# Expert phase: narrow-tile activation transposes spread over two PSUM banks, and the narrow tile's output scaling given to one engine, with the output counters renumbered

A Trainium2 kernel in raw Bass, reviewed for correctness before it was run.

## The reference

~~~python
import numpy as np
import jax
import jax.numpy as jnp
def _softmax(x, axis=-1):
    return jax.nn.softmax(x, axis=axis)
def _gelu(x):
    return jax.nn.gelu(x, approximate=True)
def _silu(x):
    return jax.nn.silu(x)
def _sigmoid(x):
    return jax.nn.sigmoid(x)
def _layernorm(x, axis=-1, eps=1e-05):
    m = jnp.mean(x, axis=axis, keepdims=True)
    v = jnp.var(x, axis=axis, keepdims=True)
    return (x - m) / jnp.sqrt(v + eps)
def _scatter_add(tgt, idx, src, axis=0):
    return tgt.at[idx].add(src)
def _segment_sum(src, seg, n):
    return jax.ops.segment_sum(src, seg, n)
kernel_name = 'mk_prb_d1_jaxref_r4_c1c510'
def setup_inputs(seed: int=0):
    np.random.seed(seed)
    _w = jnp.asarray
    def _L0_attn_setup():
        import jax, jax.numpy as jnp
        import numpy as np
        EPS = 1e-12
        def _ln(x, g, b):
            m = x.mean(-1, keepdims=True)
            v = x.var(-1, keepdims=True)
            return (x - m) / jnp.sqrt(v + EPS) * g + b
        def _shift(x):
            return jnp.pad(x[:, :-1], ((0, 0), (1, 0), (0, 0)))
        key = jax.random.key(seed)
        ks = jax.random.split(key, 20)
        B, T, H = (4, 512, 512)
        I = 4 * H
        f32 = jnp.float32
        def gamma(k):
            return 1.0 + 0.1 * jax.random.normal(k, (H,), f32)
        def beta(k):
            return 0.1 * jax.random.normal(k, (H,), f32)
        def w(k, i, o):
            return 0.02 * jax.random.normal(k, (i, o), f32)
        return {'x': jax.random.normal(ks[0], (B, T, H), f32), 'ln1_g': gamma(ks[1]), 'ln1_b': beta(ks[2]), 'ln2_g': gamma(ks[3]), 'ln2_b': beta(ks[4]), 'tm_g': gamma(ks[5]), 'tm_b': beta(ks[6]), 'time_decay': -(0.2 + jax.random.uniform(ks[7], (H,), f32)), 'time_first': jax.random.uniform(ks[8], (H,), f32), 'Wk': w(ks[9], H, H), 'Wv': w(ks[10], H, H), 'Wr': w(ks[11], H, H), 'Wo': w(ks[12], H, H), 'bo': jnp.zeros((H,), f32), 'cm_g': gamma(ks[13]), 'cm_b': beta(ks[14]), 'Wck': w(ks[15], H, I), 'Wcv': w(ks[16], I, H), 'Wcr': w(ks[17], H, H)}
    _L0_attn_in = _L0_attn_setup()
    def _L0_ffn_setup():
        import jax, jax.numpy as jnp
        import numpy as np
        B, S, HID = (2, 512, 512)
        NUM_HEADS = 16
        HEAD_DIM = HID // NUM_HEADS
        NUM_EXPERTS = 8
        TOP_K = 2
        INTER = 1024
        EPS = 1e-05
        def _rmsnorm(x, w, eps=EPS):
            return x * jax.lax.rsqrt(jnp.mean(x * x, axis=-1, keepdims=True) + eps) * w
        def _moe(x_flat, Wr, Wg, Wu, Wd):
            T = x_flat.shape[0]
            logits = x_flat @ Wr.T
            top_logits, top_idx = jax.lax.top_k(logits, TOP_K)
            probs = jax.nn.softmax(top_logits, axis=-1)
            cw = jnp.zeros((T, NUM_EXPERTS), x_flat.dtype)
            cw = cw.at[jnp.arange(T)[:, None], top_idx].add(probs)
            hg = jnp.einsum('eih,th->eti', Wg, x_flat)
            hu = jnp.einsum('eih,th->eti', Wu, x_flat)
            y = jnp.einsum('ehi,eti->eth', Wd, jax.nn.silu(hg) * hu)
            return jnp.einsum('eth,te->th', y, cw)
        key = jax.random.key(seed)
        ks = jax.random.split(key, 12)
        sd_h = 1.0 / np.sqrt(HID)
        sd_i = 1.0 / np.sqrt(INTER)
        return {'x': jax.random.normal(ks[0], (B, S, HID), jnp.float32), 'Wq': jax.random.normal(ks[1], (HID, HID), jnp.float32) * sd_h, 'Wk': jax.random.normal(ks[2], (HID, HID), jnp.float32) * sd_h, 'Wv': jax.random.normal(ks[3], (HID, HID), jnp.float32) * sd_h, 'Wo': jax.random.normal(ks[4], (HID, HID), jnp.float32) * sd_h, 'w_ln1': jnp.ones((HID,), jnp.float32), 'w_ln2': jnp.ones((HID,), jnp.float32), 'Wr': jax.random.normal(ks[5], (NUM_EXPERTS, HID), jnp.float32) * sd_h, 'Wg': jax.random.normal(ks[6], (NUM_EXPERTS, INTER, HID), jnp.float32) * sd_h, 'Wu': jax.random.normal(ks[7], (NUM_EXPERTS, INTER, HID), jnp.float32) * sd_h, 'Wd': jax.random.normal(ks[8], (NUM_EXPERTS, HID, INTER), jnp.float32) * sd_i}
    _L0_ffn_in = _L0_ffn_setup()
    _d = {'L0_attn_x': _L0_attn_in['x'], 'L0_attn_ln1_g': _L0_attn_in['ln1_g'], 'L0_attn_ln1_b': _L0_attn_in['ln1_b'], 'L0_attn_ln2_g': _L0_attn_in['ln2_g'], 'L0_attn_ln2_b': _L0_attn_in['ln2_b'], 'L0_attn_tm_g': _L0_attn_in['tm_g'], 'L0_attn_tm_b': _L0_attn_in['tm_b'], 'L0_attn_time_decay': _L0_attn_in['time_decay'], 'L0_attn_time_first': _L0_attn_in['time_first'], 'L0_attn_Wk': _L0_attn_in['Wk'], 'L0_attn_Wv': _L0_attn_in['Wv'], 'L0_attn_Wr': _L0_attn_in['Wr'], 'L0_attn_Wo': _L0_attn_in['Wo'], 'L0_attn_bo': _L0_attn_in['bo'], 'L0_attn_cm_g': _L0_attn_in['cm_g'], 'L0_attn_cm_b': _L0_attn_in['cm_b'], 'L0_attn_Wck': _L0_attn_in['Wck'], 'L0_attn_Wcv': _L0_attn_in['Wcv'], 'L0_attn_Wcr': _L0_attn_in['Wcr'], 'L0_ffn_Wq': _L0_ffn_in['Wq'], 'L0_ffn_Wk': _L0_ffn_in['Wk'], 'L0_ffn_Wv': _L0_ffn_in['Wv'], 'L0_ffn_Wo': _L0_ffn_in['Wo'], 'L0_ffn_w_ln1': _L0_ffn_in['w_ln1'], 'L0_ffn_w_ln2': _L0_ffn_in['w_ln2'], 'L0_ffn_Wr': _L0_ffn_in['Wr'], 'L0_ffn_Wg': _L0_ffn_in['Wg'], 'L0_ffn_Wu': _L0_ffn_in['Wu'], 'L0_ffn_Wd': _L0_ffn_in['Wd']}
    _x0 = _d['L0_attn_x']
    _d['L0_attn_x'] = jax.random.normal(jax.random.fold_in(jax.random.key(seed), 1), (4, 512, 512), dtype=_x0.dtype)
    del _x0
    return _d
def reference(L0_attn_x, L0_attn_ln1_g, L0_attn_ln1_b, L0_attn_ln2_g, L0_attn_ln2_b, L0_attn_tm_g, L0_attn_tm_b, L0_attn_time_decay, L0_attn_time_first, L0_attn_Wk, L0_attn_Wv, L0_attn_Wr, L0_attn_Wo, L0_attn_bo, L0_attn_cm_g, L0_attn_cm_b, L0_attn_Wck, L0_attn_Wcv, L0_attn_Wcr, L0_ffn_Wq, L0_ffn_Wk, L0_ffn_Wv, L0_ffn_Wo, L0_ffn_w_ln1, L0_ffn_w_ln2, L0_ffn_Wr, L0_ffn_Wg, L0_ffn_Wu, L0_ffn_Wd):
    def _L0_attn_ref(x, ln1_g, ln1_b, ln2_g, ln2_b, tm_g, tm_b, time_decay, time_first, Wk, Wv, Wr, Wo, bo, cm_g, cm_b, Wck, Wcv, Wcr):
        import jax, jax.numpy as jnp
        import numpy as np
        EPS = 1e-12
        def _ln(x, g, b):
            m = x.mean(-1, keepdims=True)
            v = x.var(-1, keepdims=True)
            return (x - m) / jnp.sqrt(v + EPS) * g + b
        def _shift(x):
            return jnp.pad(x[:, :-1], ((0, 0), (1, 0), (0, 0)))
        B, T, H = x.shape
        x1 = _ln(x, ln1_g, ln1_b)
        xln = _ln(x1, tm_g, tm_b)
        xs = _shift(xln)
        mix = xln * time_first + xs * (1.0 - time_first)
        v = xln @ Wv
        r = jax.nn.sigmoid(mix @ Wr)
        dec = jnp.exp(time_decay[None, :] * (T - 1 - jnp.arange(T))[:, None])
        vmix = jnp.einsum('bth,th->bh', v, dec)[:, None, :]
        time_out = r * (vmix @ Wo + bo)
        x2 = x + time_out
        xc = _ln(_ln(x2, ln2_g, ln2_b), cm_g, cm_b)
        xcs = _shift(xc)
        kc = jnp.square(jax.nn.relu(xcs @ Wck))
        vc = kc @ Wcv
        rc = jax.nn.sigmoid(xc @ Wcr)
        return x2 + rc * vc
    def _L0_ffn_ref(x, Wq, Wk, Wv, Wo, w_ln1, w_ln2, Wr, Wg, Wu, Wd):
        import jax, jax.numpy as jnp
        import numpy as np
        B, S, HID = (2, 512, 512)
        NUM_HEADS = 16
        HEAD_DIM = HID // NUM_HEADS
        NUM_EXPERTS = 8
        TOP_K = 2
        INTER = 1024
        EPS = 1e-05
        def _rmsnorm(x, w, eps=EPS):
            return x * jax.lax.rsqrt(jnp.mean(x * x, axis=-1, keepdims=True) + eps) * w
        def _moe(x_flat, Wr, Wg, Wu, Wd):
            T = x_flat.shape[0]
            logits = x_flat @ Wr.T
            top_logits, top_idx = jax.lax.top_k(logits, TOP_K)
            probs = jax.nn.softmax(top_logits, axis=-1)
            cw = jnp.zeros((T, NUM_EXPERTS), x_flat.dtype)
            cw = cw.at[jnp.arange(T)[:, None], top_idx].add(probs)
            hg = jnp.einsum('eih,th->eti', Wg, x_flat)
            hu = jnp.einsum('eih,th->eti', Wu, x_flat)
            y = jnp.einsum('ehi,eti->eth', Wd, jax.nn.silu(hg) * hu)
            return jnp.einsum('eth,te->th', y, cw)
        b, s, hid = x.shape
        residual = x
        xn = _rmsnorm(x, w_ln1)
        q = (xn @ Wq.T).reshape(b, s, NUM_HEADS, HEAD_DIM)
        k = (xn @ Wk.T).reshape(b, s, NUM_HEADS, HEAD_DIM)
        v = (xn @ Wv.T).reshape(b, s, NUM_HEADS, HEAD_DIM)
        scale = 1.0 / np.sqrt(HEAD_DIM)
        attn = jnp.einsum('bqhd,bkhd->bhqk', q, k) * scale
        causal = jnp.tril(jnp.ones((s, s), bool))
        attn = jnp.where(causal[None, None], attn, -jnp.inf)
        attn = jax.nn.softmax(attn, axis=-1)
        h = jnp.einsum('bhqk,bkhd->bqhd', attn, v).reshape(b, s, hid)
        x = residual + h @ Wo.T
        residual = x
        xn = _rmsnorm(x, w_ln2)
        moe_out = _moe(xn.reshape(-1, hid), Wr, Wg, Wu, Wd).reshape(b, s, hid)
        return residual + moe_out
    x = L0_attn_x
    xn = _layernorm(x, axis=-1)
    x = x + _L0_attn_ref(xn, L0_attn_ln1_g, L0_attn_ln1_b, L0_attn_ln2_g, L0_attn_ln2_b, L0_attn_tm_g, L0_attn_tm_b, L0_attn_time_decay, L0_attn_time_first, L0_attn_Wk, L0_attn_Wv, L0_attn_Wr, L0_attn_Wo, L0_attn_bo, L0_attn_cm_g, L0_attn_cm_b, L0_attn_Wck, L0_attn_Wcv, L0_attn_Wcr) + _L0_ffn_ref(xn, L0_ffn_Wq, L0_ffn_Wk, L0_ffn_Wv, L0_ffn_Wo, L0_ffn_w_ln1, L0_ffn_w_ln2, L0_ffn_Wr, L0_ffn_Wg, L0_ffn_Wu, L0_ffn_Wd)
    return x
_drawn_inputs = setup_inputs
def setup_inputs(seed=0):
    import zlib
    import numpy as np
    out = dict(_drawn_inputs(seed))
    spreads = {'L0_attn_bo': (0.0, 0.494), 'L0_ffn_w_ln1': (1.0, 0.6), 'L0_ffn_w_ln2': (1.0, 0.6)}
    factors = {'L0_attn_ln1_g': 8.0,
     'L0_attn_ln1_b': 6.775,
     'L0_attn_ln2_g': 8.0,
     'L0_attn_ln2_b': 8.0,
     'L0_attn_tm_g': 8.0,
     'L0_attn_tm_b': 5.715,
     'L0_attn_time_decay': 4.97,
     'L0_attn_time_first': 8.0,
     'L0_attn_Wr': 6.826,
     'L0_attn_cm_g': 8.0,
     'L0_attn_cm_b': 8.0,
     'L0_attn_Wcr': 6.846}
    for name, (base, spread) in spreads.items():
        noise = np.random.default_rng([zlib.crc32(name.encode()), seed]).standard_normal(out[name].shape)
        drawn = base * np.exp(spread * noise) if base else spread * noise
        out[name] = jnp.asarray(drawn.astype(out[name].dtype))
    for name, factor in factors.items():
        out[name] = (out[name] * factor).astype(out[name].dtype)
    return out
~~~

## The kernel before

This version failed with a data race:

~~~text
PsumBankConflict: PSUM bank conflict (core 0): PE WRITE(bank5) and the earlier Activation READ(bank5) both use PSUM bank 5, partitions 0-31, and nothing orders them: the earlier instruction is Activation instruction #1176 and engine PE is only synchronized with Activation instructions through #1175. Two engines may not access one 2048-byte PSUM bank within the same 32-partition quadrant at the same time, reads included and whether or not their bytes overlap (here partitions 0-127 on Activation and 0-127 on PE): the bank is one single-ported RAM per partition and the hardware does not arbitrate. On trn2 the NEFF runs to completion and NRT reports TRAINIUM_NC_ERROR_TYPE_PSUM_COLLISION (NRT_EXEC_COMPLETED_WITH_ERR, code 1004), a colliding read can return corrupted data and a colliding Activation or DVE write is mostly dropped; measured for every pairing of a PE write, an Activation read or write and a DVE read or write in one block, clean across quadrants and across banks. Order the two with a semaphore wait, or put them on different banks. (neuron-cc's scheduler fences such pairs, in a pass concourse does not run; Tile serializes the accesses to each PSUM bank.)
Prior Instruction I-13315 : ACT Activation wait:S[ex_a_turned]>=R[Activation_tmp_13312] out=[dt.float32r@ex_a_hi_set:[[1024, 128], [256, 2], [1, 128]]] in=[dt.float32@bank5_set:[[512, 128], [1, 256]], 0, 1, 0] func=ActivationFunctionType.Copy  update:S[ex_narrow_hi_ready]++1
[cut]
~~~

Parts that the change does not touch are left out, as marked.

~~~python
from contextlib import ExitStack
import concourse.bass as bass
from concourse import mybir
F32 = mybir.dt.float32
F32R = mybir.dt.float32r
BF16 = mybir.dt.bfloat16
ALU = mybir.AluOpType
ACT = mybir.ActivationFunctionType
AX = mybir.AxisListType
P = 128
B, S, H = 4, 512, 512
TT = S // P
HC = H // P
HEADS, HD = 16, 32
E = 8
I_CM = 2048
I_MOE = 1024
CH = 256
CK = CH // P
CHUNKS_E = I_MOE // CH
T_ALL = B * TT
TILE = 256
TP = TILE // P
UNITS = (2 * B * S - E) // P + E
WIDES = 16
NARROWS = UNITS - TP * WIDES
TILES = WIDES + NARROWS
TURN_SUBS = 2 * TP + 1
MAX_UNITS = B * S // P
ROUTE = 2 * TT * E + 2 * TT
TOKENS = B * S
SUBS = (NARROWS + 1) * TURN_SUBS
I32 = mybir.dt.int32
NEG = -1.0e30
LN_EPS = 1e-5
LN12_EPS = 1e-12
RMS_EPS = 1e-5
QK_SCALE = HD ** -0.5
# ... lines 39 to 44 left out
def time_mix_phase(nc, psum, ident, d):
    MOMENTS, AFFINE = 2 * TT + 2, 2 * TT
    STATS_A = 3 * MOMENTS + AFFINE
    STATS_C = 2 * MOMENTS + AFFINE
    signals = []
    with ExitStack() as ctx:
        def sb(name, shape, dt=F32):
            return ctx.enter_context(nc.sbuf_tensor("tm_" + name, shape, dt))
        def sem(name):
            signals.append(nc.alloc_semaphore(name="tm_" + name))
            return signals[-1]
        with ExitStack() as shared:
            w_stage = shared.enter_context(nc.sbuf_tensor("tm_w_stage", [P, 3, HC * H], F32))
# ... lines 58 to 84 left out
        A, C = 0, 1
# ... lines 86 to 124 left out
        N_CONST = 6
        CONSTS = HC + 2
        R = TT + 1
# ... lines 128 to 177 left out
        def _(pool):
# ... lines 179 to 182 left out
            def inverse_root(chain, at):
                pool.wait_ge(stat[chain], at + 2 * TT + 1)
                pool.tensor_tensor(rstd[:, chain, :], var_eps[:, chain, :], minus_half[:, :],
                                   ALU.pow).then_inc(rstd_ready[chain], 1)
            def low(dst, src, hi, hi_ready, first, step, ready):
                for c in range(HC):
                    pool.wait_ge(hi_ready, first + step * (c + 1))
# ... lines 190 to 224 left out
        def _(act):
# ... lines 226 to 251 left out
            def high_mix(b):
                for c in range(HC):
                    act.wait_ge(mix_step, b * 2 * HC + 2 * c + 2)
                    act.activation(m_hi[:, c, :], mix[:, c, :], ACT.Copy).then_inc(m_hi_ready, 1)
            def gate_r(b, before):
                if before:
# ... lines 258 to 292 left out
            for n in range(3):
                act.activation(w_hi[:, n, :, :].rearrange("p k n -> p (k n)"), w_stage[:, n, :],
                               ACT.Copy).then_inc(w_hi_ready, 1)
            norm_x1(0)
            split_x(0)
# ... lines 298 to 306 left out
        def _(dve):
            def moments(chain, src, at, eps):
# ... lines 309 to 315 left out
                dve.tensor_scalar(var_eps[:, chain, :], mv[:, chain, :, 1], eps, None, ALU.add).then_inc(stat[chain], 1)
            def scales(chain, at, turn):
                dve.wait_ge(rstd_ready[chain], turn + 1)
                dve.scalar_tensor_tensor(nmr[:, chain, :], mv[:, chain, :, 0], -1.0, rstd[:, chain, :], ALU.mult,
                                         ALU.mult).then_inc(stat[chain], 1)
# ... lines 321 to 427 left out
        def _(pe):
            def turn(src, bank, done):
                for c in range(HC):
                    for j in range(TT):
# ... lines 432 to 446 left out
            def v(b):
                for m in range(HC):
                    for k in range(HC):
                        if m == 0:
                            pe.wait_ge(x_lo_ready, b * HC + k + 1)
                        if m == 0 and k == 0:
                            pe.wait_ge(x_split, b * 2 * HC + 2 * HC)
# ... lines 454 to 499 left out
class Router:
    MEMBER, SLOTS, DONE = 1, 38 + E, 50 + E
    MASKS, CONSTS = 5, 10
    def __init__(self, nc, ctx, routing):
        def sb(nm, shape, dt=F32):
            return ctx.enter_context(nc.sbuf_tensor("rt_" + nm, shape, dt))
# ... lines 506 to 553 left out
    def use(self, ctx, rank_bank, total_bank, raw):
        def sem(nm):
            return ctx.enter_context(self.nc.semaphore("rt_" + nm))
# ... lines 557 to 705 left out
def heads_phase(nc, psum, ident, ident_bf, causal, causal_t, routing, first_tile, route, d):
    N = B * HEADS
    LAG = 5
    SLOTS = 8
    SET = 4
    PAIRS = HEADS // 2
    PAIR = 2 * HD
    V_SLOTS = 3
    O_SLOTS = 6
    RAW = 6
    STACK = 3 * HD
    DEEP = 4
    CHUNKS = I_CM // (DEEP * P)
    STEPS = N + LAG + 2
    FIRST_PROJ = HEADS + LAG + 2
    V_HI_COLS, V_HI_STEP, V_HI_TILE = 7 * HD, 4 * HD, 3 * HD
    V_LO_COLS, V_LO_STEP, V_LO_TILE = 3 * HD, 2 * HD, HD
    S_PARTS = (((3, 0),), ((2, 0), (0, 3 * P)), ((1, 0),))
    T_PARTS = (((0, 0),), ((1, 0), (3, 3 * P)), ((2, 0),))
    T_COLS = (512, 512, 256)
    T_AT = {0: 0, 1: S, 3: S + 3 * P, 2: 2 * S}
    PT_COLS = sum(T_COLS)
# ... lines 728 to 786 left out
    PIECES = len(order)
# ... lines 788 to 809 left out
    TAIL = proj_at[B - 1]
# ... lines 811 to 814 left out
    with ExitStack() as ctx:
        def sb(name, shape, dt=F32):
            return ctx.enter_context(nc.sbuf_tensor("hd_" + name, shape, dt))
        def sem(name):
            return ctx.enter_context(nc.semaphore("hd_" + name))
# ... lines 820 to 824 left out
        with ExitStack() as same:
            p_full, o, relu, a = (same.enter_context(nc.sbuf_tensor("hd_" + n, shape, F32)) for n, shape in (
# ... lines 827 to 919 left out
        CONSTS = 6
        S_BANK, T_BANK = psum[0:2], psum[2:4]
# ... lines 922 to 932 left out
        def _(sp):
# ... lines 934 to 941 left out
            def load_v(p):
                b, half, c = pair_cols(p)
                cols = slice(c * P + half * PAIR, c * P + half * PAIR + PAIR)
                sp.dma_start(v_raw[:, p % 2, :, :], d["v"][b][:, :, cols]).then_inc(v_in[p % 2], 16)
            def load_mix(b):
                sp.dma_start(x_hi[:, :, x_cols].bitcast(F32), d["xc_hi"][b]).then_inc(x_in, 16)
# ... lines 948 to 1076 left out
        def _(act):
            def weight(w):
# ... lines 1079 to 1085 left out
                else:
# ... lines 1087 to 1089 left out
                    dst = down_hi[:, m, :]
                act.activation(dst, raw[:, w % RAW, :], ACT.Copy).then_inc(w_hi_ready, 1)
            def begin(k):
                kind, b, c, m = order[k]
# ... lines 1094 to 1110 left out
            def finish(k):
                kind, b, c, m = order[k]
                if kind == "up":
                    n = ups_before[k]
                    act.wait_ge(a_full, n + 1)
                    act.activation(a_hi[:, m, :], a[:, m, :], ACT.Copy).then_inc(a_hi_ready, 1)
                if k in square_at:
                    b, j = square_at[k]
# ... lines 1119 to 1146 left out
            def high_p(i):
                act.wait_ge(exp_ready, 3 * i + 3)
                act.activation(p_hi[:, i % 2, :], p_full[:, i % 2, :], ACT.Copy).then_inc(p_hi_ready, 1)
            def inverse_sums(p):
                act.wait_ge(heads_done, 2 * p + 2)
# ... lines 1152 to 1156 left out
            def high_v(p):
# ... lines 1158 to 1162 left out
                for place in range(2):
                    act.activation(v_hi[:, p % V_SLOTS, :, place * V_HI_STEP:place * V_HI_STEP + HD],
                                   v_raw[:, p % 2, :, place * HD:(place + 1) * HD], ACT.Copy).then_inc(v_hi_ready, 1)
            def high_o(p):
                b, half, c = pair_cols(p)
                q = b * HC + c
                act.wait_ge(o_ready, p + 1)
                act.activation(o_hi[:, q % O_SLOTS, :], o[:, q % O_SLOTS, :],
                               ACT.Copy).then_inc(o_hi_ready, 1)
            def max_row(t):
                act.wait_ge(max_turned, t + 1)
                if t:
                    act.wait_ge(max_in, 16 * t)
                act.activation(max_rows[:, :], misc_bank[0:SET, :], ACT.Copy, scale=-1.0).then_inc(max_rows_ready, 1)
                act.wait_ge(max_rows_ready, t + 1)
                if t >= 2:
# ... lines 1179 to 1533 left out
def experts_phase(nc, psum, ident, routing, first_tile, d):
    C = CHUNKS_E
    WU, WD = HC * CH, 2 * HC * CH
    WW = WD + CK * H
    TURNS = NARROWS
    WIDE_A, WIDE_B, NARROW = range(3)
    PER_TURN = 3 * C
    LAST = TILES * C - TURNS * PER_TURN
    JS = (TP, TP, 1)
    SUB_AT = (0, TP, 2 * TP)
    ADDED = 16 * TURN_SUBS
    ADDED_FIRST = ADDED
    TAKEN = 3
    table, experts = routing
    first_x, first_w, gain = first_tile
    with ExitStack() as ctx:
        def sb(nm, shape, dt=F32):
            return ctx.enter_context(nc.sbuf_tensor("ex_" + nm, shape, dt))
        def sem(nm):
            return ctx.enter_context(nc.semaphore("ex_" + nm))
# ... lines 1554 to 1561 left out
        a_hi = sb("a_hi", [P, 2, CK, TILE], F32R)
        a_lo = sb("a_lo", [P, 2, CK, TILE], F32R)
        y = sb("y", [P, TURN_SUBS, H])
        fetch_at = sb("fetch_at", [P, TURN_SUBS, 2], I32)
        add_at = sb("add_at", [P, TURN_SUBS, 2], I32)
        idle = sb("idle", [P, 2 + TURN_SUBS])
        spare = sb("spare", [P, 2])
# ... lines 1569 to 1575 left out
        x_hi_ready = sem("x_hi_ready")
        x_lo_ready = sem("x_lo_ready")
        up_done = sem("up_done")
        gate_ready = sem("gate_ready")
        a_full = sem("a_full")
        wide_hi_ready = sem("wide_hi_ready")
        wide_lo_ready = sem("wide_lo_ready")
        a_turned = sem("a_turned")
        narrow_hi_ready = sem("narrow_hi_ready")
        narrow_lo_ready = sem("narrow_lo_ready")
        down_done = sem("down_done")
        y_by_act = sem("y_by_act")
        y_by_dve = sem("y_by_dve")
        y_out = sem("y_out")
        fetch_at_ready = sem("fetch_at_ready")
        add_at_ready = sem("add_at_ready")
        filled = sem("filled")
        up_bank = psum[0:CK]
        turn_bank = psum[2:4]
        y_bank = (psum[4:6], psum[6:8], psum[4:5])
        a_bank = psum[5]
        UP_PARTS = (slice(0, WU), slice(WU, WD))
        DOWN = slice(WD, WW)
        rows_in = d["rows_in"].rearrange("b s h -> (b s) h")
        block = ctx.enter_context(nc.Block())
        class Chunk:
            def __init__(self, it, k):
                self.it, self.k = it, k
                turns, at = divmod(k, PER_TURN)
                self.pos, self.c = divmod(at, C)
                self.par = self.c % 2
                self.narrow = self.pos == NARROW
                self.first = it is None and k == 0
                base = 0 if it is None else it
                self.g = base * PER_TURN + k
                self.n = base * 3 + turns * 3 + self.pos
                self.turn = base + turns
                self.wides = base * (2 * C) + turns * (2 * C) + min(at, 2 * C)
                self.narrows = base * C + turns * C + max(at - 2 * C, 0)
            def next(self, by):
                return Chunk(self.it, self.k + by)
        def steps(it, count):
            for k in range(count):
                yield Chunk(it, k)
        def runs(chunk, count):
            return count == PER_TURN or chunk.k < count
        @block.sync
        def _(sp):
            def tile(n):
                e = sp.value_load(experts[0:1, bass.ds(n, 1)], min_val=0, max_val=E - 1)
                for c in range(C):
                    sp.wait_ge(wd_lo_ready, (n - 1) * C + c + 1)
                    sp.dma_start(stage[c][:, :], d["w_moe"][e * C + c]).then_inc(stage_in[c], 16)
# ... lines 1629 to 1636 left out
        def _(pool):
            def low(chunk):
                for m in range(CK):
                    pool.wait_ge(wide_hi_ready, chunk.wides * CK + m + 1)
                    pool.tensor_tensor(a_lo[:, chunk.par, m, :], a[:, m, :], a_hi[:, chunk.par, m, :].bitcast(F32),
                                       ALU.subtract).then_inc(wide_lo_ready, 1)
            def fetch(pos, turn, count):
                at = slice(SUB_AT[pos], SUB_AT[pos] + JS[pos])
                pool.tensor_copy(fetch_at[:, at, :],
                                 table[:, bass.ds(turn * TURN_SUBS + SUB_AT[pos], JS[pos]), :]).then_inc(fetch_at_ready, 1)
                pool.wait_ge(fetch_at_ready, count)
                pool.tensor_tensor(idle[:, 1:2], idle[:, 0:1], idle[:, 0:1], ALU.add)
                for j in range(JS[pos]):
                    pool.indirect_dma_start(
                        out=x_in[pos][:, j, :], out_offset=None, in_=rows_in,
                        in_offset=bass.IndirectOffsetOnAxis(ap=fetch_at[:, SUB_AT[pos] + j, 0:1], axis=0),
                        bounds_check=TOKENS - 1, oob_is_err=False).then_inc(x_loaded[pos], 16)
            def add_rows(chunk):
                pos = chunk.pos
                pool.wait_ge(y_by_act, chunk.n + 1 + TAKEN)
                pool.wait_ge(y_by_dve, chunk.n + 1 + TAKEN)
                pool.wait_ge(y_out, chunk.turn * ADDED + ADDED_FIRST + 16 * SUB_AT[pos])
                pool.tensor_tensor(idle[:, 1:2], idle[:, 0:1], idle[:, 0:1], ALU.add)
                for j in range(JS[pos]):
                    s = SUB_AT[pos] + j
                    pool.indirect_dma_start(
                        out=d["out"], out_offset=bass.IndirectOffsetOnAxis(ap=add_at[:, s, 0:1], axis=0),
                        in_=y[:, s, :], in_offset=None, compute_op=ALU.add).then_inc(y_out, 16)
            def take_places(chunk):
                pos = chunk.pos
                at = slice(SUB_AT[pos], SUB_AT[pos] + JS[pos])
                pool.tensor_copy(add_at[:, at, :],
                                 table[:, bass.ds(chunk.turn * TURN_SUBS + SUB_AT[pos], JS[pos]), :]).then_inc(add_at_ready, 1)
            def step(chunk, more):
                ahead = chunk.next(2)
                if runs(ahead, more) and not ahead.narrow:
                    low(ahead)
                if chunk.c == C - 1:
                    add_rows(chunk)
                    if runs(chunk.next(C), more):
                        take_places(chunk.next(1))
                    if more == PER_TURN:
                        fetch(chunk.pos, chunk.turn + 1, chunk.n + 3)
            pool.memset(x_in[WIDE_B][:, :, :], 0.0).then_inc(filled, 1)
            pool.memset(x_in[NARROW][:, :, :], 0.0).then_inc(filled, 1)
# ... lines 1682 to 1687 left out
            take_places(Chunk(None, 0))
            low(Chunk(None, 0))
            low(Chunk(None, 1))
            with pool.Fori(0, TURNS) as it:
                for chunk in steps(it, PER_TURN):
# ... lines 1693 to 1699 left out
        def _(act):
            def split_up(chunk):
                act.wait_ge(stage_in[chunk.c], (chunk.n + (1 if chunk.c else 0)) * 16)
                for part in UP_PARTS:
                    act.activation(w_hi[:, chunk.par, part], stage[chunk.c][:, part], ACT.Copy).then_inc(wu_hi_ready, 1)
            def split_down(chunk):
                act.activation(w_hi[:, chunk.par, DOWN], stage[chunk.c][:, DOWN], ACT.Copy).then_inc(wd_hi_ready, 1)
            def split_x(pos, n):
                act.wait_ge(x_turned, n + 1)
                width = JS[pos] * P
                for k in range(HC):
                    at = k * width % 512
                    act.activation(x_hi[pos][:, k, :], turn_bank[k * width // 512][:, at:at + width], ACT.Copy,
                                   scale=gain[:, V_W2, k:k + 1]).then_inc(x_hi_ready, 1)
            def gates(chunk):
                if chunk.narrow:
                    act.wait_ge(up_done, chunk.g * CK + CK)
                    act.activation(gate[:, chunk.par, :], up_bank[chunk.par][:, 0:TILE], ACT.Silu).then_inc(gate_ready, CK)
                    return
                for m in range(CK):
                    act.wait_ge(up_done, chunk.g * CK + m + 1)
                    act.activation(gate[:, m, :], up_bank[m][:, 0:TILE], ACT.Silu).then_inc(gate_ready, 1)
            def high_wide(chunk):
                for m in range(CK):
                    act.wait_ge(a_full, chunk.g * CK + m + 1)
                    act.activation(a_hi[:, chunk.par, m, :], a[:, m, :], ACT.Copy).then_inc(wide_hi_ready, 1)
            def high_narrow(chunk):
                act.wait_ge(a_turned, chunk.narrows + 1)
                at = chunk.par * TILE
                act.activation(a_hi[:, chunk.par, :, 0:P],
                               a_bank[:, at:at + TILE].rearrange("p (m t) -> p m t", m=CK),
                               ACT.Copy).then_inc(narrow_hi_ready, 1)
            def output(chunk):
                pos = chunk.pos
                act.wait_ge(down_done, chunk.g + 1)
                act.wait_ge(add_at_ready, chunk.n + 1)
                act.wait_ge(y_out, chunk.turn * ADDED + (32, 64, 80)[pos])
                cols = slice(0, H // 2 if chunk.narrow else H)
                s = SUB_AT[pos]
                act.activation(y[:, s, cols], y_bank[pos][0][:, cols], ACT.Copy,
                               scale=add_at[:, s, 1:2].bitcast(F32)).then_inc(y_by_act, 1)
            def step(chunk, more):
                if runs(chunk.next(3), more):
                    act.wait_ge(up_done, (chunk.g + 2) * CK)
                    split_up(chunk.next(3))
                if runs(chunk.next(2), more):
                    gates(chunk.next(2))
                if runs(chunk.next(1), more) and chunk.next(1).narrow:
                    high_narrow(chunk.next(1))
                if runs(chunk.next(2), more):
                    act.wait_ge(down_done, chunk.g + 1)
                    if not chunk.next(2).narrow:
                        high_wide(chunk.next(2))
                    split_down(chunk.next(2))
                if chunk.c == C - 1:
# ... lines 1755 to 1764 left out
            for part in UP_PARTS:
                act.activation(w_hi[:, 0, part], stage[0][:, part], ACT.Copy).then_inc(wu_hi_ready, 1)
            split_x(WIDE_A, 0)
            act.wait_ge(stage_in[1], 16)
            for part in UP_PARTS:
                act.activation(w_hi[:, 1, part], stage[1][:, part], ACT.Copy).then_inc(wu_hi_ready, 1)
            split_down(first[0])
            gates(first[0])
            high_wide(first[0])
            act.wait_ge(stage_in[2], 16)
            for part in UP_PARTS:
                act.activation(w_hi[:, 0, part], stage[2][:, part], ACT.Copy).then_inc(wu_hi_ready, 1)
            split_down(first[1])
            gates(first[1])
# ... lines 1779 to 1785 left out
        def _(dve):
            def low(dst, src, hi):
                return dve.tensor_tensor(dst, src, hi.bitcast(F32), ALU.subtract)
            def split_up(chunk):
                for n, part in enumerate(UP_PARTS):
                    dve.wait_ge(wu_hi_ready, chunk.g * len(UP_PARTS) + n + 1)
                    low(w_lo[:, chunk.par, part], stage[chunk.c][:, part], w_hi[:, chunk.par, part]).then_inc(wu_lo_ready, 1)
            def split_down(chunk):
                dve.wait_ge(wd_hi_ready, chunk.g + 1)
                low(w_lo[:, chunk.par, DOWN], stage[chunk.c][:, DOWN], w_hi[:, chunk.par, DOWN]).then_inc(wd_lo_ready, 1)
            def split_x(pos, n):
                width = JS[pos] * P
                per_bank = 512 // width
                for k in range(HC):
                    at = k * width % 512
                    dve.wait_ge(x_hi_ready, n * HC + (k // per_bank + 1) * per_bank)
                    dve.scalar_tensor_tensor(x_lo[pos][:, k, :], turn_bank[k // per_bank][:, at:at + width],
                                             gain[:, V_W2, k:k + 1], x_hi[pos][:, k, :].bitcast(F32),
                                             ALU.mult, ALU.subtract).then_inc(x_lo_ready, 1)
            def product(chunk):
                if chunk.narrow:
                    dve.wait_ge(gate_ready, chunk.g * CK + CK)
                    if chunk.c < 2:
                        dve.wait_ge(wide_lo_ready, chunk.wides * CK - CK + chunk.c + 1)
                    else:
                        dve.wait_ge(a_turned, chunk.narrows - 1)
                    dve.tensor_tensor(a[:, chunk.par, :], gate[:, chunk.par, :], up_bank[chunk.par][:, TILE:2 * TILE],
                                      ALU.mult).then_inc(a_full, CK)
                    return
                for m in range(CK):
                    dve.wait_ge(gate_ready, chunk.g * CK + m + 1)
                    if chunk.pos == WIDE_A and chunk.c == 0:
                        if not chunk.first:
                            dve.wait_ge(a_turned, chunk.narrows - 1 + m)
                    else:
                        dve.wait_ge(wide_lo_ready, (chunk.wides - 1) * CK + m + 1)
                    dve.tensor_tensor(a[:, m, :], gate[:, m, :], up_bank[m][:, TILE:2 * TILE], ALU.mult).then_inc(a_full, 1)
            def low_narrow(chunk):
                dve.wait_ge(narrow_hi_ready, chunk.narrows + 1)
                at = chunk.par * TILE
                low(a_lo[:, chunk.par, :, 0:P], a_bank[:, at:at + TILE].rearrange("p (m t) -> p m t", m=CK),
                    a_hi[:, chunk.par, :, 0:P]).then_inc(narrow_lo_ready, 1)
            def output(chunk):
                pos = chunk.pos
                dve.wait_ge(down_done, chunk.g + 1)
                dve.wait_ge(add_at_ready, chunk.n + 1)
                dve.wait_ge(y_out, chunk.turn * ADDED + (32, 64, 80)[pos])
                cols = slice(H // 2 if chunk.narrow else 0, H)
                s = SUB_AT[pos] + JS[pos] - 1
                dve.tensor_scalar(y[:, s, cols], y_bank[pos][JS[pos] - 1][:, cols], add_at[:, s, 1:2].bitcast(F32), None,
                                  ALU.mult).then_inc(y_by_dve, 1)
            def step(chunk, more):
                if runs(chunk.next(3), more):
                    split_up(chunk.next(3))
                if runs(chunk.next(2), more):
                    product(chunk.next(2))
                if runs(chunk.next(1), more) and chunk.next(1).narrow:
                    low_narrow(chunk.next(1))
                if runs(chunk.next(2), more):
                    split_down(chunk.next(2))
                if chunk.c == C - 1:
                    output(chunk)
                if chunk.pos == WIDE_A and chunk.c == 0:
                    split_x(WIDE_B, chunk.n + 1)
                if chunk.pos == WIDE_B and more == PER_TURN:
                    if chunk.c == 0:
                        split_x(NARROW, chunk.n + 1)
                    if chunk.c == 2:
                        split_x(WIDE_A, chunk.n + 2)
            for i, sm in enumerate((y_by_act, y_by_dve)):
                dve.memset(spare[:, i:i + 1], 0.0).then_inc(sm, TAKEN)
            first = [Chunk(None, k) for k in range(3)]
            split_up(first[0])
            split_x(WIDE_A, 0)
            split_up(first[1])
            split_down(first[0])
# ... lines 1862 to 1871 left out
        def _(pe):
            def turn_x(pos, n, load):
                if load is not None:
                    pe.wait_ge(x_loaded[pos], load * 16 * JS[pos])
                    pe.wait_ge(x_lo_ready, n * HC)
                width = JS[pos] * P
                for k in range(HC):
                    for j in range(JS[pos]):
                        at = k * width % 512 + j * P
                        i = pe.transpose(turn_bank[k * width // 512][:, at:at + P], x_in[pos][:, j, k * P:(k + 1) * P], ident)
                i.then_inc(x_turned, 1)
            def up_wide(chunk):
                hi, lo = x_hi[chunk.pos], x_lo[chunk.pos]
                for m in range(CK):
                    if chunk.pos == WIDE_A and chunk.c == 0:
                        if not chunk.first:
                            pe.wait_ge(a_full, (chunk.g - 1 + m) * CK)
                    else:
                        pe.wait_ge(a_full, (chunk.g - 1) * CK + m + 1)
                    for half, w0 in enumerate((0, WU)):
                        if m == 0:
                            pe.wait_ge(wu_lo_ready, chunk.g * len(UP_PARTS) + half + 1)
                        for k in range(HC):
                            cols = slice(w0 + k * CH + m * P, w0 + k * CH + (m + 1) * P)
                            last = mm3(pe, up_bank[m][:, half * TILE:(half + 1) * TILE], w_hi[:, chunk.par, cols],
                                       w_lo[:, chunk.par, cols], hi[:, k, :], lo[:, k, :], k == 0, k == HC - 1)
                    last.then_inc(up_done, 1)
            def up_narrow(chunk):
                hi, lo = x_hi[NARROW], x_lo[NARROW]
                pe.wait_ge(wu_lo_ready, (chunk.g + 1) * len(UP_PARTS))
                pe.wait_ge(a_full, (chunk.g - 1) * CK + (1 if chunk.c == 0 else 0))
                def both(w, k):
                    return w[:, chunk.par, 0:WD].rearrange("p (u k n) -> p k u n", u=2, k=HC)[:, k]
                for k in range(HC):
                    last = mm3(pe, up_bank[chunk.par][:, :].rearrange("p (u n) -> p u n", u=2), hi[:, k, :], lo[:, k, :],
                               both(w_hi, k), both(w_lo, k), k == 0, k == HC - 1)
                last.then_inc(up_done, CK)
            def up(chunk):
                if chunk.c == 0:
                    pe.wait_ge(x_lo_ready, chunk.n * HC + HC)
                if chunk.narrow:
                    up_narrow(chunk)
                else:
                    up_wide(chunk)
            def turn_a(chunk):
                pe.wait_ge(a_full, (chunk.g + 1) * CK)
                if chunk.c == 0:
                    pe.wait_ge(y_by_dve, chunk.n - 1 + TAKEN)
                if chunk.c >= 2:
                    pe.wait_ge(narrow_lo_ready, chunk.narrows - 1)
                for m in range(CK):
                    at = chunk.par * TILE + m * P
                    i = pe.transpose(a_bank[:, at:at + P], a[:, chunk.par, m * P:(m + 1) * P], ident)
                i.then_inc(a_turned, 1)
            def down(chunk):
                pe.wait_ge(wd_lo_ready, chunk.g + 1)
                if chunk.narrow:
                    pe.wait_ge(narrow_lo_ready, chunk.narrows + 1)
                else:
                    pe.wait_ge(wide_lo_ready, chunk.wides * CK + CK)
                if chunk.c == 0:
                    before = chunk.n + TAKEN - chunk.pos % 2 * 2 - chunk.pos // 2
                    pe.wait_ge(y_by_act, before)
                    pe.wait_ge(y_by_dve, before)
                for j in range(JS[chunk.pos]):
                    for m in range(CK):
                        cols = slice(j * P, (j + 1) * P)
                        wrows = slice(WD + m * H, WD + (m + 1) * H)
                        last = mm3(pe, y_bank[chunk.pos][j][:, :], a_hi[:, chunk.par, m, cols], a_lo[:, chunk.par, m, cols],
                                   w_hi[:, chunk.par, wrows], w_lo[:, chunk.par, wrows], chunk.c == 0 and m == 0,
                                   chunk.c == C - 1 and m == CK - 1)
                last.then_inc(down_done, 1)
            def step(chunk, more):
                if runs(chunk.next(2), more):
                    up(chunk.next(2))
                if runs(chunk.next(1), more) and chunk.next(1).narrow:
                    turn_a(chunk.next(1))
                down(chunk)
                if chunk.pos == WIDE_A and chunk.c == 0:
                    turn_x(WIDE_B, chunk.n + 1, chunk.turn + 1)
                if chunk.pos == WIDE_B and more == PER_TURN:
                    if chunk.c == 0:
                        turn_x(NARROW, chunk.n + 1, chunk.turn + 1)
                    if chunk.c == 2:
                        turn_x(WIDE_A, chunk.n + 2, chunk.turn + 1)
            turn_x(WIDE_A, 0, None)
            up(Chunk(None, 0))
# ... lines 1959 to 1964 left out
def project_phase(nc, psum, ident, d):
    N_W = 3
    with ExitStack() as ctx:
        def sb(name, shape, dt=F32):
            return ctx.enter_context(nc.sbuf_tensor("pj_" + name, shape, dt))
        def sem(name):
            return ctx.enter_context(nc.semaphore("pj_" + name))
# ... lines 1972 to 2050 left out
        def _(act):
# ... lines 2052 to 2055 left out
            def scaled(b):
                act.wait_ge(rstd_ready, b + 1)
                for j in range(TT):
                    act.activation(xn[:, j, :], xn[:, j, :], ACT.Copy, scale=rstd[:, j:j + 1]).then_inc(norm_ready, 1)
            def high_w(n):
                act.wait_ge(w_in[n], 16)
                act.activation(w_hi[:, n, :, :].rearrange("p k n -> p (k n)"), w_stage[:, n, :],
                               ACT.Copy).then_inc(w_hi_ready, 1)
            def high_x(b):
                for c in range(HC):
# ... lines 2066 to 2068 left out
            def high(dst, bank, done, ready, out, b):
                for m in range(HC):
                    act.wait_ge(done, b * HC + m + 1)
                    if b and m == 0:
                        act.wait_ge(out, b * 16 * 8)
                    act.activation(dst[:, m, :], psum[bank + m][:, :], ACT.Copy).then_inc(ready, 1)
            def rows_v(b):
                for j in range(TT):
                    act.wait_ge(v_done, b * TT + j + 1)
                    if b and j == 0:
                        act.wait_ge(v_out, b * 16)
                    act.activation(v[:, j, :], psum[j][:, :], ACT.Copy).then_inc(v_ready, 1)
            act.preload_act_table_set("natural_log_exp_and_others")
            squares(0)
# ... lines 2083 to 2098 left out
        def _(dve):
# ... lines 2100 to 2107 left out
            def low_x(b):
                for c in range(HC):
                    dve.wait_ge(x_hi_ready, b * HC + c + 1)
                    dve.scalar_tensor_tensor(x_lo[:, b % 2, c, :], psum[HC + c][:, :], vecs[:, V_W1, c:c + 1],
                                             x_hi[:, b % 2, c, :].bitcast(F32), ALU.mult,
                                             ALU.subtract).then_inc(x_lo_ready, 1)
            def low(dst, hi, bank, hi_ready, ready, out, b):
                for m in range(HC):
                    dve.wait_ge(hi_ready, b * HC + m + 1)
# ... lines 2117 to 2134 left out
        def _(pe):
            def turn(b):
                pe.wait_ge(norm_ready, b * TT + TT)
                for c in range(HC):
# ... lines 2139 to 2161 left out
            for b in range(B):
                if b == 0:
                    pe.wait_ge(w_lo_ready, 1)
                pe.wait_ge(x_lo_ready, b * HC + HC)
                by_feature(0, b, HC, q_done)
                if b == 0:
# ... lines 2168 to 2174 left out
def constants(nc, ident, ident_bf, causal, causal_t, d):
    with ExitStack() as ctx:
        filled = ctx.enter_context(nc.semaphore("c_filled"))
        block = ctx.enter_context(nc.Block())
        @block.gpsimd
        def _(pool):
            pool.memset(ident[:, :], 0.0).then_inc(filled, 1)
            pool.memset(ident_bf[:, :], 0.0).then_inc(filled, 1)
            pool.memset(causal[:, :], 0.0).then_inc(filled, 1)
# ... lines 2184 to 2193 left out
def build(nc, d):
    for name, shape in (("xn", [B, S, H]), ("x2", [B, S, H]), ("rc", [B, S, H]), ("rows_in", [B, S, H]),
                        ("xc_hi", [B, P, HC, S]), ("xc_lo", [B, P, HC, S]),
                        ("qk", [B, HC, 3 * HD, HC, 2, S]), ("v", [B, P, TT, H])):
        d[name] = nc.dram_tensor("scratch_" + name, shape, F32, kind="Internal").ap()
    d["table"] = nc.dram_tensor("scratch_table", [P * SUBS, 2], I32, kind="Internal").ap()
    with ExitStack() as ctx:
        psum = [ctx.enter_context(nc.psum_tensor(f"bank{n}", [P, 512], F32)) for n in range(8)]
        ident = ctx.enter_context(nc.sbuf_tensor("ident", [P, P], F32))
        ident_bf = ctx.enter_context(nc.sbuf_tensor("ident_bf", [P, P], BF16))
        causal = ctx.enter_context(nc.sbuf_tensor("causal", [P, P], BF16))
        causal_t = ctx.enter_context(nc.sbuf_tensor("causal_t", [P, P], BF16))
        routing = (ctx.enter_context(nc.sbuf_tensor("table", [P, SUBS, 2], I32)),
                   ctx.enter_context(nc.sbuf_tensor("experts", [P, TILES], I32)))
        def first_tensors(scope, name):
            return (scope.enter_context(nc.sbuf_tensor(name + "_x", [P, TP, H], F32)),
                    scope.enter_context(nc.sbuf_tensor(name + "_w", [P, 2 * HC * CH + CK * H], F32)),
                    scope.enter_context(nc.sbuf_tensor(name + "_gain", [P, 8, HC], F32)))
# ... lines 2212 to 2220 left out
def kernel(**inputs):
# ... lines 2222 to 2253 left out
    d = {n[3:]: nc.dram_tensor(n, a.shape, F32, kind="ExternalInput").ap() for n, a in arrays.items()}
    d["out"] = nc.dram_tensor("out", [TOKENS + TILE, H], F32, kind="ExternalOutput").ap()
# ... lines 2256 to 2259 left out
~~~

## The change

The change removes the PSUM bank sharing around the narrow tile of each turn. Transposed activations of even chunks go to bank 5 and those of odd chunks to bank 3, which the token transposes leave idle at that point, so PE can fill one bank while Activation and DVE read the other. The narrow tile's output, which lies in the single bank 4, is now scaled wholly by Activation. DVE therefore counts only wide outputs, and a new `pairs` index supplies the values for every wait on `y_by_dve`.

~~~diff
--- before.py
+++ after.py
@@ -1592,9 +1592,9 @@
         filled = sem("filled")
         up_bank = psum[0:CK]
         turn_bank = psum[2:4]
         y_bank = (psum[4:6], psum[6:8], psum[4:5])
-        a_bank = psum[5]
+        a_bank = (psum[5], psum[3])
         UP_PARTS = (slice(0, WU), slice(WU, WD))
         DOWN = slice(WD, WW)
         rows_in = d["rows_in"].rearrange("b s h -> (b s) h")
         block = ctx.enter_context(nc.Block())
@@ -1609,8 +1609,9 @@
                 base = 0 if it is None else it
                 self.g = base * PER_TURN + k
                 self.n = base * 3 + turns * 3 + self.pos
                 self.turn = base + turns
+                self.pairs = self.turn * 2 + min(self.pos, 2)
                 self.wides = base * (2 * C) + turns * (2 * C) + min(at, 2 * C)
                 self.narrows = base * C + turns * C + max(at - 2 * C, 0)
             def next(self, by):
                 return Chunk(self.it, self.k + by)
@@ -1653,9 +1654,9 @@
                         bounds_check=TOKENS - 1, oob_is_err=False).then_inc(x_loaded[pos], 16)
             def add_rows(chunk):
                 pos = chunk.pos
                 pool.wait_ge(y_by_act, chunk.n + 1 + TAKEN)
-                pool.wait_ge(y_by_dve, chunk.n + 1 + TAKEN)
+                pool.wait_ge(y_by_dve, chunk.pairs + (0 if chunk.narrow else 1) + TAKEN)
                 pool.wait_ge(y_out, chunk.turn * ADDED + ADDED_FIRST + 16 * SUB_AT[pos])
                 pool.tensor_tensor(idle[:, 1:2], idle[:, 0:1], idle[:, 0:1], ALU.add)
                 for j in range(JS[pos]):
                     s = SUB_AT[pos] + j
@@ -1724,20 +1725,18 @@
                     act.wait_ge(a_full, chunk.g * CK + m + 1)
                     act.activation(a_hi[:, chunk.par, m, :], a[:, m, :], ACT.Copy).then_inc(wide_hi_ready, 1)
             def high_narrow(chunk):
                 act.wait_ge(a_turned, chunk.narrows + 1)
-                at = chunk.par * TILE
                 act.activation(a_hi[:, chunk.par, :, 0:P],
-                               a_bank[:, at:at + TILE].rearrange("p (m t) -> p m t", m=CK),
+                               a_bank[chunk.par][:, 0:TILE].rearrange("p (m t) -> p m t", m=CK),
                                ACT.Copy).then_inc(narrow_hi_ready, 1)
             def output(chunk):
                 pos = chunk.pos
                 act.wait_ge(down_done, chunk.g + 1)
                 act.wait_ge(add_at_ready, chunk.n + 1)
                 act.wait_ge(y_out, chunk.turn * ADDED + (32, 64, 80)[pos])
-                cols = slice(0, H // 2 if chunk.narrow else H)
                 s = SUB_AT[pos]
-                act.activation(y[:, s, cols], y_bank[pos][0][:, cols], ACT.Copy,
+                act.activation(y[:, s, :], y_bank[pos][0][:, :], ACT.Copy,
                                scale=add_at[:, s, 1:2].bitcast(F32)).then_inc(y_by_act, 1)
             def step(chunk, more):
                 if runs(chunk.next(3), more):
                     act.wait_ge(up_done, (chunk.g + 2) * CK)
@@ -1821,19 +1820,17 @@
                         dve.wait_ge(wide_lo_ready, (chunk.wides - 1) * CK + m + 1)
                     dve.tensor_tensor(a[:, m, :], gate[:, m, :], up_bank[m][:, TILE:2 * TILE], ALU.mult).then_inc(a_full, 1)
             def low_narrow(chunk):
                 dve.wait_ge(narrow_hi_ready, chunk.narrows + 1)
-                at = chunk.par * TILE
-                low(a_lo[:, chunk.par, :, 0:P], a_bank[:, at:at + TILE].rearrange("p (m t) -> p m t", m=CK),
+                low(a_lo[:, chunk.par, :, 0:P], a_bank[chunk.par][:, 0:TILE].rearrange("p (m t) -> p m t", m=CK),
                     a_hi[:, chunk.par, :, 0:P]).then_inc(narrow_lo_ready, 1)
             def output(chunk):
                 pos = chunk.pos
                 dve.wait_ge(down_done, chunk.g + 1)
                 dve.wait_ge(add_at_ready, chunk.n + 1)
                 dve.wait_ge(y_out, chunk.turn * ADDED + (32, 64, 80)[pos])
-                cols = slice(H // 2 if chunk.narrow else 0, H)
-                s = SUB_AT[pos] + JS[pos] - 1
-                dve.tensor_scalar(y[:, s, cols], y_bank[pos][JS[pos] - 1][:, cols], add_at[:, s, 1:2].bitcast(F32), None,
+                s = SUB_AT[pos] + 1
+                dve.tensor_scalar(y[:, s, :], y_bank[pos][1][:, :], add_at[:, s, 1:2].bitcast(F32), None,
                                   ALU.mult).then_inc(y_by_dve, 1)
             def step(chunk, more):
                 if runs(chunk.next(3), more):
                     split_up(chunk.next(3))
@@ -1842,9 +1839,9 @@
                 if runs(chunk.next(1), more) and chunk.next(1).narrow:
                     low_narrow(chunk.next(1))
                 if runs(chunk.next(2), more):
                     split_down(chunk.next(2))
-                if chunk.c == C - 1:
+                if chunk.c == C - 1 and not chunk.narrow:
                     output(chunk)
                 if chunk.pos == WIDE_A and chunk.c == 0:
                     split_x(WIDE_B, chunk.n + 1)
                 if chunk.pos == WIDE_B and more == PER_TURN:
@@ -1915,25 +1912,25 @@
                     up_wide(chunk)
             def turn_a(chunk):
                 pe.wait_ge(a_full, (chunk.g + 1) * CK)
                 if chunk.c == 0:
-                    pe.wait_ge(y_by_dve, chunk.n - 1 + TAKEN)
+                    pe.wait_ge(y_by_dve, chunk.pairs - 1 + TAKEN)
+                if chunk.c == 1:
+                    pe.wait_ge(x_lo_ready, chunk.n * HC + 2 * HC)
                 if chunk.c >= 2:
                     pe.wait_ge(narrow_lo_ready, chunk.narrows - 1)
                 for m in range(CK):
-                    at = chunk.par * TILE + m * P
-                    i = pe.transpose(a_bank[:, at:at + P], a[:, chunk.par, m * P:(m + 1) * P], ident)
+                    i = pe.transpose(a_bank[chunk.par][:, m * P:(m + 1) * P], a[:, chunk.par, m * P:(m + 1) * P], ident)
                 i.then_inc(a_turned, 1)
             def down(chunk):
                 pe.wait_ge(wd_lo_ready, chunk.g + 1)
                 if chunk.narrow:
                     pe.wait_ge(narrow_lo_ready, chunk.narrows + 1)
                 else:
                     pe.wait_ge(wide_lo_ready, chunk.wides * CK + CK)
                 if chunk.c == 0:
-                    before = chunk.n + TAKEN - chunk.pos % 2 * 2 - chunk.pos // 2
-                    pe.wait_ge(y_by_act, before)
-                    pe.wait_ge(y_by_dve, before)
+                    pe.wait_ge(y_by_act, chunk.n + TAKEN - (0, 2, 1)[chunk.pos])
+                    pe.wait_ge(y_by_dve, chunk.pairs + TAKEN - 1)
                 for j in range(JS[chunk.pos]):
                     for m in range(CK):
                         cols = slice(j * P, (j + 1) * P)
                         wrows = slice(WD + m * H, WD + (m + 1) * H)
~~~

## The check

The check is the build for the chip, then a run in the instruction-level simulator with its race detector on. The run must end, and the outputs must be finite and agree with the reference within bounds. The ways it can end:

A. it passes
B. a data race: two accesses to the same memory (SBUF, PSUM or DRAM) that nothing orders, a PSUM bank conflict among them
C. a semaphore race: a wait that different increments can meet, or an increment or clear that is not ordered with a wait and can change what the wait sees
D. deadlock or hang: instructions wait on each other for ever, whether the build finds the cycle, the simulator stops, or the run times out
E. NaN or inf turns up in an output or on the way
F. wrong values: finite, but they differ from the reference by more than the check allows
G. a read of memory that was never written or still holds another tile's data, or an access out of bounds
H. the build refuses the kernel: no space, an operand or instruction that the hardware rules do not allow, or a check of the builder such as low-precision accumulation
I. the chip stops the program with an error

## The review, before the run

Constants: C = 4, 7 turns of 12 chunks, then 8 wide chunks. Within turn t, k = 0–3 is WIDE_A, 4–7 WIDE_B and 8–11 NARROW. PE step k runs `up(k+2)`, `turn_a(k+1)`, `down(k)`, then `turn_x`.

**Bank 3 (newly shared, least trusted).**
- `turn_x(WIDE_A, chunk.n + 2, ...)` fills banks 2 and 3 at step 6. The c=1 `turn_a` writes bank 3 at step 8.
- Its guard is `pe.wait_ge(x_lo_ready, chunk.n * HC + 2 * HC)`. With n = 3t+2 that is (3t+4)·4, the count after next WIDE_A's split (tile 3t+3). DVE's k=2,3 parts wait for all four `x_hi_ready` increments, so Activation's reads are covered too.
- No cycle: DVE makes that split in step 6, and `up(10)`, just ahead on PE, already needs DVE's step 7.
- c=3 writes bank 3 again after `narrow_lo_ready >= narrows - 1` = 4t+2, so c=1 was read by DVE and, through `narrow_hi_ready`, by Activation.
- `turn_x(WIDE_B)` in the next turn rewrites bank 3. `down(11)`, earlier on PE, waited for `narrow_lo_ready` 4t+4.
- The narrow `turn_x` has width 128, so all four k stay in bank 2.

**Bank 5.**
- The c=0 `turn_a` waits for `y_by_dve >= pairs - 1 + TAKEN` = 2t+1+3, which is this turn's WIDE_A output, bank 5's only other reader.
- c=2 waits for 4t+1, so both reads of c=0 are done. The reported pair (c=1 write against c=0 read) is now on different banks.
- Next turn's WIDE_A `down` follows `down(10)` and `down(11)`, which waited for the last bank 5 reads.

**Bank 4.** Only Activation reads it now, so two engines no longer read it together. Narrow `down` waits for `y_by_act` 3t+1+3 (WIDE_A taken). The next WIDE_A waits for 3(t+1)+3 (narrow taken).

**Banks 6 and 7.** WIDE_B waits for `y_by_act` 3t−1+3 and `y_by_dve` 2t+3, both the previous WIDE_B.

**`y_by_dve` totals.** DVE starts at 3 and adds two per turn. `add_rows` wants 2t+1, 2t+2 and 2t+2, plus 3, for the three positions. All are reached. WIDE_A `down` wants 2t−1+3, the previous WIDE_A. At t=0 its wait is 2, under the initial 3.

**Lost DVE ordering.** DVE no longer waits for the narrow tile's last `down_done`. Its `w_lo` rewrites are still ordered: `wd_hi_ready` follows Activation's `act.wait_ge(down_done, chunk.g + 1)`, and `wu_hi_ready` follows `up_done`. `a_lo` is ordered through `narrow_hi_ready`.

**SBUF.** Activation writes all of `y[:, 4, :]` after `y_out` 80t+80, the previous narrow add. DVE writes subs 1 and 3 only. `add_at` is rewritten after `add_rows` has waited for both consumers and earlier adds.

**Banks 0 and 1, `a`, `gate`.** Waits are unchanged. Narrow `up` at c=0 waits for 2(g−1)+1. WIDE_A c=0 waits for 2(g−1) and 2g. `product` waits for the transposes of the slots it reuses.

**Progress.** PE step 10 needs products 10 and 11 from DVE steps 8 and 9. `turn_a(11)` needs DVE step 8. Activation step 10 needs PE step 10. Every dependency points backward or earlier within a step. The last 8 chunks run no narrow work.

**Shapes and numerics.** Each transpose pair fills columns 0–255 of its bank, matching `[:, 0:TILE]` split by m. `y_bank[pos][1]` exists for both wide positions. Scaling is the same arithmetic as before. The new expressions use forms already present.

What remains is code not shown, and that the earlier run stopped in the first narrow tile, so later turns and the final comparison had not been reached.

A 0.82, B 0.06, C 0.02, D 0.03, E 0.01, F 0.04, G 0.01, H 0.01, I 0.00

Forecast: A

## The result

The version passed the check. It also gave the right result on a Trainium2 chip.

## Why

Write t for the turn and k for the chunk within it (0 to 11; the narrow chunks are 8 to 11, c = 0 to 3). PE's step k runs `up(chunk.next(2))`, then `turn_a(chunk.next(1))`, then `down(chunk)`.

**The two narrow banks.** `turn_a` for c+1 stands just before `down` for c. `down` is where PE waits `pe.wait_ge(narrow_lo_ready, chunk.narrows + 1)`, which covers DVE's read and, through `narrow_hi_ready`, Activation's. So PE transposes c+1 before it knows that c has been read.

The earlier version put both chunks in halves of `psum[5]`. Its run stopped on a PE write of bank 5 that was not ordered after Activation's read in `high_narrow`. Separate halves do not help, because the rule is per bank and 32-partition quadrant.

With `a_bank = (psum[5], psum[3])` neighbours differ, and c+2 shares a bank with c. By then `down` for c is behind PE, and the wait `narrow_lo_ready >= narrows - 1` says the same. Keeping one bank is the slip that failed.

**Bank 3 against the token transposes.** The next WIDE_A tile fills banks 2 and 3 in step 6. The c=1 `turn_a` runs in step 8 and waits for `chunk.n * HC + 2 * HC`. With n = 3t+2 this is 4(3t+4), the count after that tile's split. The same step's `up` already waits for a DVE `split_up` that follows this split in DVE's order, so the new wait states an order already present and cannot close a cycle. Before bank 3 takes the next WIDE_B tile, PE has passed the last narrow `down`.

**Renumbered `y_by_dve`.** DVE now adds two per turn, starting from 3. For the narrow tile `pairs` is 2t+2, so c=0's `turn_a` waits for 2t+4, this turn's WIDE_A output, the last other read of bank 5. The `down` waits are 2t+2, 2t+3 and 2t+4: the previous WIDE_A, the previous WIDE_B and this WIDE_A. `add_rows` waits for 2t+4, 2t+5 and 2t+5. All are reached.

Leaving `chunk.n - 1 + TAKEN` in `turn_a` would have asked for 3t+4. That is right at t=0. At t=1 it is 7, while DVE has given 6 until its WIDE_B output. In code order PE's `turn_a` for k=8 comes before `down` for k=7, and DVE's WIDE_B output waits for that `down`. PE would wait for DVE and DVE for PE (not run).

**Bank 4.** In the earlier version Activation and DVE each read half of the narrow result in `psum[4]`, both after the same waits on `down_done`, `add_at_ready` and `y_out`. The printed lines put no order between them, and two reads of one bank count as a conflict. Now only Activation reads it: `y[:, s, :]` from `y_bank[pos][0]`. The tool message shown is about bank 5, so this second conflict is read from the code, not seen in a run shown here.

**What DVE's dropped output had ordered.** `w_lo` is still rewritten only after PE's reads. Activation waits for `up_done` or `down_done` before the high half, and DVE waits for that half.

**Not settled.** No run has only one of the two repairs, so the evidence does not show that each was needed. The tool message does not name the chunk of the earlier conflict. The omitted lines are not argued here; the passing run covers them for its inputs.

## On a chip

The race detector asks whether anything orders two accesses, and this run passed it; the Trainium skill's "PSUM — Partial Sum Buffer" says that hardware does not arbitrate and that a collision ends in status 1004, with mostly wrong data for colliding reads. Here this version also gave the right result on a Trainium2 chip, and the waits traced above order the bank accesses they were traced for, whatever the timing; how many chip runs were made is not shown.

## The review in hindsight

The forecast was right. The deciding steps were the bank 3 and bank 5 entries, where each transpose was set against the last reader of its bank, and the entry on `y_by_dve` totals, which showed that the renumbered waits it lists are reached.

Two statements went further than the evidence. "The reported pair (c=1 write against c=0 read)" and "the earlier run stopped in the first narrow tile" are not in the tool message, which gives a read of bank 5 (by its semaphore, the one in `high_narrow`) and a PE write, but no chunk. In the old code c=3 against c=2 has the same gap.

For c=3 the review rightly used the `narrow_lo_ready >= narrows - 1` wait; PE's earlier `down` carries the same order, and the review used such `down` waits for the next turn's writes of banks 3 and 5. Neither point changes the conclusion.

## What to carry to other kernels

When a producer runs one item ahead of the point where it learns that the last item was read, consider giving neighbouring items different PSUM banks, and check the wait that orders item i+2 after every read of item i; column halves of one bank still conflict when nothing orders the accesses, reads by two engines included. When a bank is borrowed from another use, check the last reader before the loan and the first writer after it. When an engine stops incrementing a semaphore on some trips, recompute every wait on it for trip 0, trip 1 and a general trip, since a stale formula can agree on the first trip and fail on the second.
